# A change to a kernel

A Trainium2 kernel in Tile. Each change is traced through the code before it is run; then its result is given, and at the end why.

## The inputs

From the reference program:

~~~python
kernel_name = 'mk_gnn_resnorm_d1_gnn_r8_658456'
_drawn_inputs = setup_inputs
def setup_inputs(seed: int=0):
    np.random.seed(seed)
    _w = jnp.asarray
    def _rec_inputs():
        import jax
        import jax.numpy as jnp
        _gk = jax.random.key(seed)
        x = -0.0005121 + 1.001 * jax.random.normal(jax.random.fold_in(_gk, 1), (12500, 64), jnp.float32)
        src = jax.random.randint(jax.random.fold_in(_gk, 2), (400000,), 0, 12500, jnp.int32)
        dst = jnp.minimum((12500 * jax.random.uniform(jax.random.fold_in(_gk, 3), (400000,)) ** 2.0).astype(jnp.int32), 99999)
        _o = jnp.argsort(dst, stable=True)
        src = src[_o]
        dst = dst[_o]
        edge_attr_64 = -9.77346e-05 + 0.999888 * jax.random.normal(jax.random.fold_in(_gk, 12), (400000, 64), jnp.float32)
        return (x, src, dst, edge_attr_64)
    x, src, dst, edge_attr_64 = _rec_inputs()
    def _L0_gnn_setup():
        import jax, jax.numpy as jnp
        import numpy as np
        N_NODES = 6250
        N_EDGES = 100000
        NDIM_IN = 64
        EDIM = 64
        NDIM_OUT = 64
        key = jax.random.key(seed)
        ks = jax.random.split(key, 8)
        def xav(k, shape):
            fan_in, fan_out = (shape[0], shape[-1])
            std = np.sqrt(2.0) * np.sqrt(2.0 / (fan_in + fan_out))
            return jax.random.normal(k, shape, dtype=jnp.float32) * std
        return {'nfeats': jax.random.normal(ks[0], (N_NODES, NDIM_IN), dtype=jnp.float32), 'efeats': jax.random.normal(ks[1], (N_EDGES, EDIM), dtype=jnp.float32), 'W_ne': xav(ks[2], (NDIM_IN + EDIM, NDIM_OUT)), 'W_attn': xav(ks[3], (2 * NDIM_IN + EDIM, 1)), 'b_attn': jnp.zeros((1,), dtype=jnp.float32), 'W_out': xav(ks[4], (NDIM_IN + NDIM_OUT, NDIM_OUT)), 'src': jax.random.randint(ks[5], (N_EDGES,), 0, N_NODES, dtype=jnp.int64 if jax.config.jax_enable_x64 else jnp.int32), 'dst': jax.random.randint(ks[6], (N_EDGES,), 0, N_NODES, dtype=jnp.int64 if jax.config.jax_enable_x64 else jnp.int32)}
    _L0_gnn_all = _L0_gnn_setup()
    _L0_gnn_in = {k: v for k, v in _L0_gnn_all.items() if k in ('W_ne', 'W_attn', 'b_attn', 'W_out')}
    del _L0_gnn_all
    return {'x': x, 'src': src, 'dst': dst, 'edge_attr_64': edge_attr_64, 'L0_gnn_W_ne': _L0_gnn_in['W_ne'], 'L0_gnn_W_attn': _L0_gnn_in['W_attn'], 'L0_gnn_b_attn': _L0_gnn_in['b_attn'], 'L0_gnn_W_out': _L0_gnn_in['W_out']}
def setup_inputs(seed=0):
    import zlib
    import numpy as np
    out = dict(_drawn_inputs(seed))
    spreads = {}
    factors = {}
    for name, (base, spread) in spreads.items():
        noise = np.random.default_rng([zlib.crc32(name.encode()), seed]).standard_normal(out[name].shape)
        drawn = base * np.exp(spread * noise) if base else spread * noise
        out[name] = jnp.asarray(drawn.astype(out[name].dtype))
    for name, factor in factors.items():
        out[name] = (out[name] * factor).astype(out[name].dtype)
    return out
~~~

## The kernel

This version passes the check below.

~~~python
from contextlib import ExitStack
import concourse.bass as bass
import concourse.tile as tile
from concourse import mybir
from concourse.bass import ds
from concourse.masks import make_identity
from concourse._compat import with_exitstack
F32 = mybir.dt.float32
I32 = mybir.dt.int32
AF = mybir.ActivationFunctionType
OP = mybir.AluOpType
AX = mybir.AxisListType
P = 128
T = 4
GE = P * T
U = 16
LOOK = 4
SLOPE = 0.01
EPS = 1e-5
FAR = 2.0 ** 112
FLOOR = -1e31
@with_exitstack
def kernel_body(
    ctx: ExitStack,
    tc: tile.TileContext,
    x: bass.AP,
    dst: bass.AP,
    idx: bass.AP,
    edge: bass.AP,
    w_ne: bass.AP,
    w_attn: bass.AP,
    b_attn: bass.AP,
    w_out: bass.AP,
    out: bass.AP,
):
    nc = tc.nc
    N, D = x.shape
    E = edge.shape[0]
    NB = (N + P - 1) // P
    NFULL = N // P
    TAIL = N - NFULL * P
    NG = idx.shape[0]
    NSLOT = U + LOOK
    RW = D + 2
    AW = D + RW
    const = ctx.enter_context(tc.tile_pool(name="const", bufs=1))
    dram = ctx.enter_context(tc.tile_pool(name="dram", bufs=1, space=bass.MemoryType.DRAM))
    ident = const.tile([P, P], F32, name="ident")
    make_identity(nc, ident)
    attn = const.tile([P, 3 * D], F32, name="attn")
    nc.sync.dma_start(out=attn, in_=w_attn.rearrange("k o -> o k").to_broadcast([P, 3 * D]))
    b_col = const.tile([P, 1], F32, name="b_col")
    nc.sync.dma_start(out=b_col, in_=b_attn.unsqueeze(0).to_broadcast([P, 1]))
    wne = const.tile([P, D], F32, name="wne")
    nc.scalar.dma_start(out=wne[0:D, :], in_=w_ne[D:2 * D, :])
    nc.scalar.dma_start(out=wne[D:2 * D, :], in_=w_ne[0:D, :])
    wout = const.tile([D, 2, D], F32, name="wout")
    nc.scalar.dma_start(out=wout, in_=w_out.rearrange("(h k) o -> k h o", h=2))
    w_edge = attn[:, 2 * D:3 * D].unsqueeze(1)
    part = const.tile([P, 1], F32, name="part")
    nc.gpsimd.iota(part, pattern=[[0, 1]], base=0, channel_multiplier=1,
                   allow_small_or_imprecise_dtypes=True)
    blkbase = const.tile([P, NB + 1], F32, name="blkbase")
    nc.gpsimd.iota(blkbase, pattern=[[P, NB + 1]], base=0, channel_multiplier=0,
                   allow_small_or_imprecise_dtypes=True)
    negslot = const.tile([P, 1], F32, name="negslot")
    nc.vector.tensor_scalar(negslot, part, -FAR, None, op0=OP.mult)
    blk_col = const.tile([P, 1], F32, name="blk_col")
    nc.vector.tensor_scalar(blk_col, part, -float(NB), None, op0=OP.add)
    acc = const.tile([P, NB + 1, AW], F32, name="acc")
    nc.gpsimd.memset(acc, 0.0)
    st = const.tile([P, NB + 1, 3], F32, name="st")
    nc.vector.memset(st[:, :, 0:2], 0.0)
    nc.vector.memset(st[:, :, 2:3], FLOOR)
    table = dram.tile([NB * P, RW], F32, name="table")
    xt = const.tile([P, NB, RW], F32, name="xt")
    nc.vector.memset(xt[:, NFULL:NB, :], 0.0)
    nc.vector.memset(xt[:, :, D + 1:D + 2], 1.0)
    CB = 14
    with tc.tile_pool(name="pre", bufs=2) as pre:
        for c0 in range(0, NB, CB):
            c1 = min(c0 + CB, NB)
            f1 = min(c1, NFULL)
            n = c1 - c0
            if f1 > c0:
                nc.sync.dma_start(
                    out=xt[:, c0:f1, 0:D],
                    in_=x[c0 * P:f1 * P, :].rearrange("(b p) f -> p b f", p=P))
            if c1 > NFULL:
                nc.sync.dma_start(out=xt[0:TAIL, NFULL, 0:D], in_=x[NFULL * P:N, :])
            for k, to in ((0, xt[:, c0:c1, D]), (1, st[:, c0:c1, 0])):
                prod = pre.tile([P, CB, D], F32, name="prod")
                nc.vector.tensor_tensor(
                    prod[:, :n, :], xt[:, c0:c1, 0:D],
                    attn[:, k * D:(k + 1) * D].unsqueeze(1).to_broadcast([P, n, D]), op=OP.mult)
                nc.vector.tensor_reduce(to, prod[:, :n, :], axis=AX.X, op=OP.add)
            nc.scalar.dma_start(
                out=table[c0 * P:c1 * P, :].rearrange("(b p) f -> p b f", p=P),
                in_=xt[:, c0:c1, :])
    nc.vector.tensor_scalar(st[:, 0:NB, 0], st[:, 0:NB, 0], b_col, None, op0=OP.add)
    nc.vector.tensor_scalar(st[:, 0:NB, 1], st[:, 0:NB, 0], SLOPE, None, op0=OP.mult)
    first_k = const.tile([P, 1], F32, name="first_k")
    end_k = const.tile([P, 1], F32, name="end_k")
    off_col = const.tile([P, 1], F32, name="off_col")
    total = const.tile([1, 1], I32, name="total")
    NJ = (NG + P - 1) // P
    NGF = E // GE
    with tc.tile_pool(name="rng", bufs=1) as rng, \
            tc.tile_pool(name="rngp", bufs=1, space=bass.MemoryType.PSUM) as rngp:
        dg = rng.tile([P, NJ, GE], I32, name="dg")
        gmin = rng.tile([P, NJ], F32, name="gmin")
        gmax = rng.tile([P, NJ], F32, name="gmax")
        nc.vector.memset(gmin, 1e9)
        nc.vector.memset(gmax, -1e9)
        j1 = NGF // P
        rest = NGF - j1 * P
        nc.sync.dma_start(out=dg[:, 0:j1, :],
                          in_=dst[0:j1 * P * GE].rearrange("(j p e) -> p j e", p=P, e=GE))
        nc.sync.dma_start(out=dg[0:rest, j1, :],
                          in_=dst[j1 * P * GE:NGF * GE].rearrange("(p e) -> p e", e=GE))
        n_last = rest
        if NG > NGF:
            nc.sync.dma_start(out=dg[rest:rest + 1, j1, :], in_=dst[E - GE:E].unsqueeze(0))
            n_last = rest + 1
        for op, to in ((OP.min, gmin), (OP.max, gmax)):
            nc.vector.tensor_reduce(to[:, 0:j1], dg[:, 0:j1, :], axis=AX.X, op=op)
            nc.vector.tensor_reduce(to[0:n_last, j1:j1 + 1], dg[0:n_last, j1:j1 + 1, :], axis=AX.X, op=op)
        pmin = rngp.tile([P, NJ, P], F32, name="pmin")
        pmax = rngp.tile([P, NJ, P], F32, name="pmax")
        for j in range(NJ):
            nc.tensor.transpose(pmin[:, j, :], gmin[:, j:j + 1].to_broadcast([P, P]), ident)
            nc.tensor.transpose(pmax[:, j, :], gmax[:, j:j + 1].to_broadcast([P, P]), ident)
        lo = rng.tile([P, 1], F32, name="lo")
        hi = rng.tile([P, 1], F32, name="hi")
        nc.vector.tensor_scalar(lo, part, float(P), None, op0=OP.mult)
        nc.vector.tensor_scalar(hi, part, float(P), float(P - 1), op0=OP.mult, op1=OP.add)
        gno = rng.tile([P, NJ, P], F32, name="gno")
        nc.gpsimd.iota(gno, pattern=[[P, NJ], [1, P]], base=1, channel_multiplier=0,
                       allow_small_or_imprecise_dtypes=True)
        met = rng.tile([P, NJ, P], F32, name="met")
        mark = rng.tile([P, NJ, P], F32, name="mark")
        nc.vector.tensor_scalar(met, pmin, hi, None, op0=OP.is_le)
        nc.vector.scalar_tensor_tensor(met, pmax, lo, met, op0=OP.is_ge, op1=OP.mult)
        last = rng.tile([P, 1], F32, name="last")
        nfirst = rng.tile([P, 1], F32, name="nfirst")
        first = rng.tile([P, 1], F32, name="first")
        cnt = rng.tile([P, 1], F32, name="cnt")
        nc.vector.tensor_tensor(mark, met, gno, op=OP.mult)
        nc.vector.tensor_reduce(last, mark, axis=AX.XY, op=OP.max)
        nc.vector.tensor_scalar(gno, gno, -1.0, float(NG + 1), op0=OP.mult, op1=OP.add)
        nc.vector.tensor_tensor(mark, met, gno, op=OP.mult)
        nc.vector.tensor_reduce(nfirst, mark, axis=AX.XY, op=OP.max)
        nc.vector.tensor_scalar(first, nfirst, -1.0, float(NG), op0=OP.mult, op1=OP.add)
        nc.vector.tensor_sub(cnt, last, first)
        nc.vector.tensor_scalar(cnt, cnt, 0.0, None, op0=OP.max)
        ones = rng.tile([P, P], F32, name="ones")
        nc.gpsimd.memset(ones, 1.0)
        upto = rng.tile([P, P], F32, name="upto")
        nc.gpsimd.affine_select(out=upto, in_=ones, pattern=[[1, P]], compare_op=OP.is_ge,
                                fill=0.0, base=0, channel_multiplier=-1)
        pend = rngp.tile([P, 1], F32, name="pend")
        nc.tensor.matmul(pend, upto, cnt, start=True, stop=True)
        nc.vector.tensor_copy(end_k, pend)
        nc.vector.tensor_sub(first_k, end_k, cnt)
        nc.vector.tensor_sub(off_col, first, first_k)
        ptot = rngp.tile([1, 1], F32, name="ptot")
        nc.tensor.matmul(ptot, ones[:, 0:1], cnt, start=True, stop=True)
        nc.vector.tensor_copy(total, ptot)
    kk = const.tile([P, NSLOT], F32, name="kk")
    nc.gpsimd.iota(kk, pattern=[[1, NSLOT]], base=0, channel_multiplier=0,
                   allow_small_or_imprecise_dtypes=True)
    ent = const.tile([1, NSLOT, 4], I32, name="ent")
    ent_next = const.tile([1, NSLOT, 4], I32, name="ent_next")
    nc.vector.memset(ent_next, 0)
    ring_idx = [const.tile([P, 2 * T], I32, name=f"ring_idx{u}") for u in range(U)]
    ring = [const.tile([P, T, AW], F32, name=f"ring{u}") for u in range(U)]
    work = ctx.enter_context(tc.tile_pool(name="work", bufs=2))
    tiny = ctx.enter_context(tc.tile_pool(name="tiny", bufs=4))
    def entries(psum, to):
        hit = tiny.tile([P, NSLOT], F32, name="hit")
        nc.vector.tensor_scalar(hit, kk, end_k, None, op0=OP.is_lt)
        nc.vector.scalar_tensor_tensor(hit, kk, first_k, hit, op0=OP.is_ge, op1=OP.mult)
        pe = psum.tile([1, 2, 64], F32, name="pe", bufs=1)
        nc.tensor.matmul(pe[:, 0, 0:NSLOT], off_col, hit, start=True, stop=True)
        nc.tensor.matmul(pe[:, 1, 0:NSLOT], blk_col, hit, start=True, stop=True)
        grp = tiny.tile([1, NSLOT], F32, name="grp")
        nc.vector.tensor_tensor(grp, kk[0:1, :], pe[:, 0, 0:NSLOT], op=OP.add)
        nc.vector.tensor_scalar(grp, grp, float(NG - 1), None, op0=OP.min)
        nc.vector.tensor_copy(to[:, :, 0], grp)
        nc.vector.tensor_scalar(to[:, :, 1], grp, float(GE), float(E - GE), op0=OP.mult, op1=OP.min)
        nc.vector.tensor_scalar(to[:, :, 2], pe[:, 1, 0:NSLOT], float(NB), None, op0=OP.add)
    within = "the entries are clamped where they are made"
    def load(i, u):
        g, e0 = (
            nc.values_load(ent[0:1, i, c:c + 1], engines=(mybir.EngineType.SP,), min_val=0,
                           max_val=m, skip_runtime_bounds_check_because=within)
            for c, m in ((0, NG - 1), (1, E - GE)))
        nc.sync.dma_start(out=ring_idx[u], in_=idx[ds(g, 1)].rearrange("o p c -> (o p) c"))
        nc.sync.dma_start(out=ring[u][:, :, 0:D],
                          in_=edge[ds(e0, GE), :].rearrange("(p t) f -> p t f", t=T))
        for t in range(T):
            nc.gpsimd.indirect_dma_start(
                out=ring[u][:, t, D:AW], out_offset=None, in_=table[:, :],
                in_offset=bass.IndirectOffsetOnAxis(ap=ring_idx[u][:, t:t + 1], axis=0))
    def scores(psum, i):
        xi, z = ring_idx[i], ring[i]
        b = nc.values_load(ent[0:1, i, 2:3], engines=(mybir.EngineType.DVE,), min_val=0,
                           max_val=NB, skip_runtime_bounds_check_because=within)
        dcol = tiny.tile([P, T], F32, name="dcol")
        nc.vector.tensor_scalar(dcol, xi[:, T:2 * T], blkbase[:, ds(b, 1)], None, op0=OP.subtract)
        pd = psum.tile([P, T, P], F32, name="pd")
        for t in range(T):
            nc.tensor.transpose(pd[:, t, :], dcol[:, t:t + 1].to_broadcast([P, P]), ident)
        pen = work.tile([P, T, P], F32, name="pen")
        nc.scalar.activation(pen, pd, AF.Abs, bias=negslot, scale=FAR)
        prod = work.tile([P, T, D], F32, name="prod")
        nc.vector.tensor_tensor(prod, z[:, :, 0:D], w_edge.to_broadcast([P, T, D]), op=OP.mult)
        s = tiny.tile([P, T], F32, name="s")
        nc.vector.tensor_reduce(s, prod, axis=AX.X, op=OP.add)
        nc.vector.tensor_tensor(s, s, z[:, :, 2 * D], op=OP.add)
        psc = psum.tile([P, T, P], F32, name="psc")
        for t in range(T):
            nc.tensor.transpose(psc[:, t, :], s[:, t:t + 1].to_broadcast([P, P]), ident)
        return b, pd, pen, psc
    def maxima(b, pd, pen, psc):
        m = work.tile([P, T, P], F32, name="m")
        gm = tiny.tile([P, 1], F32, name="gm")
        nc.vector.tensor_tensor_reduce(
            m.rearrange("p t e -> p (t e)"), psc.rearrange("p t e -> p (t e)"),
            pen.rearrange("p t e -> p (t e)"), 1.0, -3e38, OP.subtract, OP.max, gm)
        sb = st[:, ds(b, 1), :].rearrange("p o c -> p (o c)")
        y = tiny.tile([P, 1], F32, name="y")
        nc.vector.tensor_tensor(y, gm, sb[:, 0:1], op=OP.add)
        top = tiny.tile([P, 1], F32, name="top")
        nc.vector.scalar_tensor_tensor(top, y, SLOPE, y, op0=OP.mult, op1=OP.max)
        nc.vector.tensor_tensor(top, top, sb[:, 2:3], op=OP.max)
        bias = tiny.tile([P, 3], F32, name="bias")
        nc.vector.tensor_scalar(bias, sb, top, None, op0=OP.subtract)
        nc.vector.tensor_copy(sb[:, 2:3], top)
        nc.scalar.activation(pd, m, AF.Exp, bias=bias[:, 0:1])
        low = work.tile([P, T, P], F32, name="low")
        nc.scalar.activation(low, m, AF.Exp, bias=bias[:, 1:2], scale=SLOPE)
        corr = tiny.tile([P, 1], F32, name="corr")
        nc.scalar.activation(corr, bias[:, 2:3], AF.Exp)
        return low, corr
    def weights(psum, pd, low):
        w = work.tile([P, T, P], F32, name="w")
        nc.vector.tensor_tensor(w, pd, low, op=OP.max)
        pw = psum.tile([P, T, P], F32, name="pw")
        for t in range(T):
            nc.tensor.transpose(pw[:, t, :], w[:, t, :], ident)
        wt = work.tile([P, T, P], F32, name="wt")
        nc.scalar.activation(wt, pw, AF.Copy)
        return wt
    def sums(psum, i, b, corr, wt):
        pg = psum.tile([P, AW], F32, name="pg", bufs=1)
        for t in range(T):
            nc.tensor.matmul(pg, wt[:, t, :], ring[i][:, t, :], start=(t == 0), stop=(t == T - 1))
        return b, corr, pg
    def add(b, corr, pg):
        ab = acc[:, ds(b, 1), :].rearrange("p o c -> p (o c)")
        nc.vector.scalar_tensor_tensor(ab, ab, corr, pg, op0=OP.mult, op1=OP.add)
    with tc.tile_pool(name="psum", bufs=2, space=bass.MemoryType.PSUM) as psum:
        entries(psum, ent_next)
        nc.vector.tensor_copy(ent, ent_next)
        for i in range(LOOK):
            load(i, i)
        n_items = nc.values_load(total[0:1, 0:1], min_val=1, max_val=NB * NG,
                                 skip_runtime_bounds_check_because=within)
        with tc.For_i(0, n_items, U):
            nc.vector.tensor_scalar(kk, kk, float(U), None, op0=OP.add)
            entries(psum, ent_next)
            with tc.manual_schedule():
                ahead = scores(psum, 0)
                weighed = summed = None
                for i in range(U):
                    load(i + LOOK, (i + LOOK) % U)
                    b, pd, pen, psc = ahead
                    low, corr = maxima(b, pd, pen, psc)
                    if i + 1 < U:
                        ahead = scores(psum, i + 1)
                    if summed is not None:
                        add(*summed)
                        summed = None
                    wt = weights(psum, pd, low)
                    if weighed is not None:
                        summed = sums(psum, *weighed)
                    weighed = (i, b, corr, wt)
                add(*summed)
                add(*sums(psum, *weighed))
            nc.vector.tensor_copy(ent, ent_next)
    with tc.tile_pool(name="fin", bufs=2) as fin, \
            tc.tile_pool(name="finp", bufs=2, space=bass.MemoryType.PSUM) as finp:
        NBC = 4
        for c0 in range(0, NB, NBC):
            n = min(NBC, NB - c0)
            bs = slice(c0, c0 + n)
            rden = fin.tile([P, NBC], F32, name="rden")
            nc.vector.tensor_scalar(rden[:, :n], acc[:, bs, AW - 1], 1e-30, None, op0=OP.max)
            nc.vector.reciprocal(rden[:, :n], rden[:, :n])
            gn = fin.tile([P, NBC, 2 * D], F32, name="gn")
            nc.vector.tensor_tensor(gn[:, :n, :], acc[:, bs, 0:2 * D],
                                    rden[:, :n].unsqueeze(2).to_broadcast([P, n, 2 * D]), op=OP.mult)
            pgt = finp.tile([P, NBC, P], F32, name="pgt")
            pxt = finp.tile([D, NBC, P], F32, name="pxt")
            for j in range(n):
                nc.tensor.transpose(pgt[:, j, :], gn[:, j, :], ident)
                nc.tensor.transpose(pxt[:, j, :], xt[:, c0 + j, 0:D], ident)
            gt = fin.tile([P, NBC, P], F32, name="gt")
            nc.scalar.activation(gt[:, :n, :], pgt[:, :n, :], AF.Copy)
            xtt = fin.tile([D, NBC, P], F32, name="xtt")
            nc.scalar.activation(xtt[:, :n, :], pxt[:, :n, :], AF.Copy)
            pz = finp.tile([D, NBC, P], F32, name="pz")
            nc.tensor.matmul(pz[:, :n, :], wne, gt[:, :n, :], start=True, stop=True)
            zt = fin.tile([D, NBC, P], F32, name="zt")
            nc.vector.tensor_copy(zt[:, :n, :], pz[:, :n, :])
            po = finp.tile([P, NBC, D], F32, name="po")
            for j in range(n):
                nc.tensor.matmul(po[:, j, :], xtt[:, j, :], wout[:, 0, :], start=True, stop=False)
                nc.tensor.matmul(po[:, j, :], zt[:, j, :], wout[:, 1, :], start=False, stop=True)
            yv = fin.tile([P, NBC, D], F32, name="yv")
            nc.vector.scalar_tensor_tensor(yv[:, :n, :], po[:, :n, :], 0.0, xt[:, bs, 0:D],
                                           op0=OP.max, op1=OP.add)
            stat = fin.tile([P, 2, NBC], F32, name="stat")
            nc.vector.tensor_reduce(stat[:, 0, :n], yv[:, :n, :], axis=AX.X, op=OP.add)
            nc.vector.tensor_scalar(stat[:, 0, :n], stat[:, 0, :n], 1.0 / D, None, op0=OP.mult)
            nc.vector.tensor_tensor(yv[:, :n, :], yv[:, :n, :],
                                    stat[:, 0, :n].unsqueeze(2).to_broadcast([P, n, D]),
                                    op=OP.subtract)
            sq = fin.tile([P, NBC, D], F32, name="sq")
            nc.scalar.activation(sq[:, :n, :], yv[:, :n, :], AF.Square)
            nc.vector.tensor_reduce(stat[:, 1, :n], sq[:, :n, :], axis=AX.X, op=OP.add)
            nc.vector.tensor_scalar(stat[:, 1, :n], stat[:, 1, :n], 1.0 / D, EPS,
                                    op0=OP.mult, op1=OP.add)
            nc.scalar.activation(stat[:, 1, :n], stat[:, 1, :n], AF.Sqrt)
            nc.vector.reciprocal(stat[:, 1, :n], stat[:, 1, :n])
            nc.vector.tensor_tensor(yv[:, :n, :], yv[:, :n, :],
                                    stat[:, 1, :n].unsqueeze(2).to_broadcast([P, n, D]),
                                    op=OP.mult)
            f1 = min(c0 + n, NFULL)
            if f1 > c0:
                nc.sync.dma_start(
                    out=out[c0 * P:f1 * P, :].rearrange("(b p) f -> p b f", p=P),
                    in_=yv[:, 0:f1 - c0, :])
            if c0 + n > NFULL:
                nc.sync.dma_start(out=out[NFULL * P:N, :], in_=yv[0:TAIL, NFULL - c0, :])
def _groups(src, dst):
    import numpy as np
    n = src.shape[0]
    full = n // GE
    def rows(a):
        return a[:full * GE].reshape(full, P, T)
    parts = [np.concatenate([rows(src), rows(dst)], axis=2)]
    if n > full * GE:
        held = np.full(full * GE - (n - GE), -1, dst.dtype)
        last = np.concatenate([held, dst[full * GE:]])
        parts.append(np.concatenate([src[n - GE:].reshape(1, P, T), last.reshape(1, P, T)], axis=2))
    return np.ascontiguousarray(np.concatenate(parts, axis=0))
def kernel(x, src, dst, edge_attr_64, L0_gnn_W_ne, L0_gnn_W_attn, L0_gnn_b_attn, L0_gnn_W_out):
    import numpy as np
    import concourse.bacc as bacc
    from concourse.bass_utils import run_bass_kernel_spmd
    src, dst = np.asarray(src), np.asarray(dst)
    arrays = {
        "x": np.asarray(x),
        "dst": dst,
        "idx": _groups(src, dst),
        "edge": np.asarray(edge_attr_64),
        "w_ne": np.asarray(L0_gnn_W_ne),
        "w_attn": np.asarray(L0_gnn_W_attn),
        "b_attn": np.asarray(L0_gnn_b_attn),
        "w_out": np.asarray(L0_gnn_W_out),
    }
    nc = bacc.Bacc("TRN2", target_bir_lowering=False, num_devices=1)
    maps, args = {}, []
    for name, a in arrays.items():
        a = np.ascontiguousarray(a)
        maps[f"in_{name}_dram"] = a
        args.append(nc.dram_tensor(f"in_{name}_dram", a.shape, mybir.dt.from_np(a.dtype),
                                   kind="ExternalInput").ap())
    args.append(nc.dram_tensor("out_0_dram", arrays["x"].shape, F32, kind="ExternalOutput").ap())
    with tile.TileContext(nc) as tc:
        kernel_body(tc, *args)
    r = run_bass_kernel_spmd(nc, [maps], core_ids=[0])
    return r.results[0]["out_0_dram"]
~~~

## The check

Each version is built for the chip and then run in the instruction-level simulator with its race detector on. The run must end, and the outputs must be finite and agree with the reference within bounds. A version can fail by a data race, a semaphore race, a deadlock, NaN or inf, wrong values, a read of memory that it has not written, or a refusal by the build. The simulator fills memory that was never written with NaN and refuses most reads of bytes that still belong to an earlier tile. Tile gives a tile its slot at its first write; tiles of one tag take their slots in the order in which the code first writes them, while other ready work may be reordered; a deadlock over slots is found when the kernel is built. The race detector takes semaphore waits and drains, with what follows from them, as order. Queue order serves between TensorE's matmuls and transposes, except in the row-tile case below; on another engine it does not order a compute instruction's write after an earlier compute instruction's read, whatever the distance. It also counts as data races, when nothing orders them, two engines on one PSUM bank and 32-partition quadrant, reads included; two matmuls from different row tiles of one tiling mode into one bank and quadrant; and two Pool instructions in which different Q7 cores both read or both write the same 16 partitions, the cores being counted from each operand's start partition. A wait on an engine's compute instruction covers its earlier compute instructions. Most reads of SBUF or PSUM bytes last written under another tensor's name are refused, padding included.

## Change 1, to the kernel above

~~~diff
--- before.py
+++ after.py
@@ -19,20 +19,466 @@
 EPS = 1e-5
 FAR = 2.0 ** 112
 FLOOR = -1e31
-@with_exitstack
-def kernel_body(
-    ctx: ExitStack,
-    tc: tile.TileContext,
-    x: bass.AP,
-    dst: bass.AP,
-    idx: bass.AP,
-    edge: bass.AP,
-    w_ne: bass.AP,
-    w_attn: bass.AP,
-    b_attn: bass.AP,
-    w_out: bass.AP,
-    out: bass.AP,
-):
+S = 48
+BG = 32
+SG = 4
+HQ = 4
+EW = 65
+ZB = 11
+HB = 9
+NBC = 4
+BF16 = mybir.dt.bfloat16
+EngineType = mybir.EngineType
+def sorted_path(ctx, tc, x, dst, idx, edge, w_ne, w_attn, b_attn, w_out, out, flag):
+    nc = tc.nc
+    N, D = x.shape
+    E = edge.shape[0]
+    NB = (N + P - 1) // P
+    NFULL = N // P
+    TAIL = N - NFULL * P
+    NG = idx.shape[0]
+    REST = E - (NG - 1) * GE
+    RP = REST // T
+    assert REST == P and NG % BG
+    within = "a destination is a node"
+    const = ctx.enter_context(tc.tile_pool(name="const", bufs=1))
+    dram = ctx.enter_context(tc.tile_pool(name="dram", bufs=1, space=bass.MemoryType.DRAM))
+    ident = const.tile([P, P], F32, name="ident")
+    make_identity(nc, ident)
+    ones_row = const.tile([1, P], F32, name="ones_row")
+    nc.vector.memset(ones_row, 1.0)
+    order = const.tile([P, P], F32, name="order")
+    nc.vector.tensor_copy(order.rearrange("k (g h) -> k h g", h=HQ),
+                          ident.rearrange("k (h g) -> k h g", h=HQ))
+    attn = const.tile([P, 3 * D], F32, name="attn")
+    b_col = const.tile([P, 1], F32, name="b_col")
+    wne = const.tile([P, D], F32, name="wne")
+    wout = const.tile([D, 2, D], F32, name="wout")
+    slots = const.tile([P, S], F32, name="slots")
+    nc.gpsimd.iota(slots, pattern=[[1, S]], base=0, channel_multiplier=0,
+                   allow_small_or_imprecise_dtypes=True)
+    w_edge = attn[:, 2 * D:3 * D].unsqueeze(1)
+    w_src = attn[:, 0:D].unsqueeze(1)
+    acc = const.tile([P, N + S], F32, name="acc")
+    table = dram.tile([NB * P, EW], F32, name="table")
+    early = dram.tile([NB * P, D], F32, name="early")
+    sdflat = dram.tile([NB * P + S], F32, name="sdflat")
+    d0i = const.tile([1, NG], I32, name="d0i")
+    d0b = const.tile([P, NG], F32, name="d0b")
+    worst = const.tile([P, 2], F32, name="worst")
+    loop = ExitStack()
+    chunks = loop.enter_context(tc.tile_pool(name="chunks", bufs=2))
+    feats = loop.enter_context(tc.tile_pool(name="feats", bufs=ZB))
+    psum = loop.enter_context(tc.tile_pool(name="psum", bufs=2, space=bass.MemoryType.PSUM))
+    def indices(g0, G):
+        raw = chunks.tile([BG, P * 2 * T], I32, name="raw", bufs=1)
+        if g0 + G < NG:
+            nc.sync.dma_start(out=raw[0:G], in_=idx[g0:g0 + G].rearrange("g p c -> g (p c)"))
+        else:
+            nc.vector.memset(raw, 0)
+            if G > 1:
+                nc.sync.dma_start(out=raw[0:G - 1], in_=idx[g0:g0 + G - 1].rearrange("g p c -> g (p c)"))
+            nc.sync.dma_start(out=raw[G - 1:G, 0:RP * 2 * T],
+                              in_=idx[NG - 1:NG, P - RP:P].rearrange("g p c -> g (p c)"))
+        nat = chunks.tile([BG, P * 2 * T], F32, name="nat", bufs=1)
+        nc.vector.tensor_copy(nat[0:G], raw[0:G])
+        pp = psum.tile([P, 2 * T, BG], F32, name="pp", bufs=1)
+        for c in range(2 * T):
+            nc.tensor.transpose(pp[:, c, 0:G], nat[0:G].rearrange("g (p c) -> g c p", c=2 * T)[:, c, :],
+                                ident[0:G, 0:G])
+        srcs = chunks.tile([P, T, BG], I32, name="srcs")
+        nc.vector.tensor_copy(srcs[:, :, 0:G], pp[:, 0:T, 0:G])
+        return srcs, pp
+    def slots_of(g0, G, pp):
+        drel = chunks.tile([P, T, BG], F32, name="drel")
+        nc.vector.tensor_tensor(drel[:, :, 0:G], pp[:, T:2 * T, 0:G],
+                                d0b[:, g0:g0 + G].unsqueeze(1).to_broadcast([P, T, G]), op=OP.subtract)
+        if g0 + G == NG:
+            nc.vector.memset(drel[RP:2 * RP, :, G - 1:G], -1.0)
+            nc.vector.memset(drel[2 * RP:P, :, G - 1:G], -1.0)
+        far = tiny.tile([P, 1], F32, name="far")
+        nc.vector.tensor_reduce(far, drel[:, :, 0:G], axis=AX.XY, op=OP.max)
+        nc.vector.tensor_tensor(worst[:, 0:1], worst[:, 0:1], far, op=OP.max)
+        return drel
+    def gather(g0, n, srcs, b0, plain):
+        z = feats.tile([P, SG, T, D + EW], F32, name="z")
+        whole = min(n, NG - 1 - g0)
+        for g in range(whole):
+            nc.sync.dma_start(out=z[:, g, :, 0:D],
+                              in_=edge[(g0 + g) * GE:(g0 + g + 1) * GE, :].rearrange("(p t) f -> p t f", t=T))
+        if whole < n:
+            nc.vector.memset(z[:, n - 1, :, 0:D], 0.0)
+            nc.sync.dma_start(out=z[0:RP, n - 1, :, 0:D],
+                              in_=edge[E - REST:E, :].rearrange("(p t) f -> p t f", t=T))
+        for g in range(n):
+            for t in range(T):
+                at = srcs[:, t, g0 + g - b0:g0 + g - b0 + 1]
+                nc.gpsimd.indirect_dma_start(
+                    out=z[:, g, t, D:2 * D] if plain else z[:, g, t, D:D + EW], out_offset=None,
+                    in_=x[:, :] if plain else table[:, :],
+                    in_offset=bass.IndirectOffsetOnAxis(ap=at, axis=0))
+        return z
+    def scores(g0, n, z, drel, b0, y, plain):
+        b = g0 - b0
+        wrow = tiny.tile([1, SG, S], F32, name="wrow")
+        _, vs = nc.values_load_multi_w_load_instructions(
+            d0i[0:1, g0:g0 + n], engines=(EngineType.SP,), min_val=0, max_val=N - 1,
+            skip_runtime_bounds_check_because=within)
+        for g in range(n):
+            nc.sync.dma_start(out=wrow[:, g, :], in_=sdflat[ds(vs[g], S)].unsqueeze(0))
+        win = psum.tile([P, SG, S], F32, name="win", bufs=1)
+        nc.tensor.matmul(win[:, 0:n, :], ones_row, wrow[:, 0:n, :], start=True, stop=True)
+        yb = y[:, :, b:b + n].rearrange("p t g -> p g t")
+        prod = work.tile([P, SG, T, D], F32, name="prod", bufs=1)
+        nc.vector.tensor_tensor(prod[:, 0:n], z[:, 0:n, :, 0:D],
+                                w_edge.unsqueeze(1).to_broadcast([P, n, T, D]), op=OP.mult)
+        nc.vector.tensor_reduce(yb, prod[:, 0:n], axis=AX.X, op=OP.add)
+        if plain:
+            nc.vector.tensor_tensor(prod[:, 0:n], z[:, 0:n, :, D:2 * D],
+                                    w_src.unsqueeze(1).to_broadcast([P, n, T, D]), op=OP.mult)
+            nc.vector.tensor_reduce(z[:, 0:n, :, 2 * D], prod[:, 0:n], axis=AX.X, op=OP.add)
+        nc.vector.tensor_tensor(yb, yb, z[:, 0:n, :, 2 * D], op=OP.add)
+        hot = work.tile([P, SG, T, S], BF16, name="hot", bufs=HB)
+        nc.vector.tensor_tensor(
+            hot[:, 0:n], slots.unsqueeze(1).unsqueeze(1).to_broadcast([P, n, T, S]),
+            drel[:, :, b:b + n].rearrange("p t g -> p g t").unsqueeze(3).to_broadcast([P, n, T, S]),
+            op=OP.is_equal)
+        at = work.tile([P, SG, T, D], F32, name="prod", bufs=1)[:, :, :, 0:S]
+        nc.vector.tensor_tensor(at[:, 0:n], hot[:, 0:n],
+                                win[:, 0:n].unsqueeze(2).to_broadcast([P, n, T, S]), op=OP.mult)
+        sdst = tiny.tile([P, SG, T], F32, name="sdst")
+        nc.vector.tensor_reduce(sdst[:, 0:n], at[:, 0:n], axis=AX.X, op=OP.add)
+        nc.vector.tensor_tensor(sdst[:, 0:n], sdst[:, 0:n], yb, op=OP.add)
+        nc.vector.scalar_tensor_tensor(yb, sdst[:, 0:n], SLOPE, sdst[:, 0:n], op0=OP.mult, op1=OP.max)
+        return hot
+    def to_row(col):
+        p = psum.tile([P, 3, P], F32, name="sm")[:, 0, :]
+        nc.tensor.matmul(p[0:1, :], col, order, start=True, stop=True)
+        return p[0:1, :]
+    def to_col(row):
+        by_row = tiny.tile([1, P], F32, name="by_row")
+        nc.vector.tensor_copy(by_row.rearrange("o (h g) -> o h g", h=HQ),
+                              row.rearrange("o (g h) -> o h g", h=HQ))
+        p = psum.tile([P, 3, P], F32, name="sm")[:, 0, :]
+        nc.tensor.matmul(p[:, 0:1], by_row, ones_row[:, 0:1], start=True, stop=True)
+        s = tiny.tile([P, 1], F32, name="col")
+        nc.vector.tensor_copy(s, p[:, 0:1])
+        return s
+    def neighbours(g0, G):
+        d3 = rows.tile([P, P + 2], I32, name="d3", bufs=2)
+        last = g0 + G == NG
+        if G < BG:
+            nc.vector.memset(d3, N)
+        n = G - 1 if last else G
+        for h in range(HQ):
+            r0 = 0
+            if g0 == 0 and h == 0:
+                nc.vector.memset(d3[0:1, 0:1], -1)
+                nc.sync.dma_start(out=d3[0:1, 1:P + 2], in_=dst[0:P + 1].unsqueeze(0))
+                r0 = 1
+            if n > r0:
+                at = dst[(g0 + r0) * GE + h * P - 1:(g0 + r0) * GE + h * P]
+                nc.sync.dma_start(out=d3[h * BG + r0:h * BG + n, :],
+                                  in_=bass.AP(at.tensor, at.offset, [[GE, n - r0], [1, P + 2]]))
+        if last:
+            nc.sync.dma_start(out=d3[n:n + 1, 0:P + 1], in_=dst[E - P - 1:E].unsqueeze(0))
+        return d3
+    def softmax(G, y, d3, carry, first):
+        R = HQ * G
+        far = rows.tile([P, P + 2], F32, name="far3")
+        nc.vector.tensor_scalar(far, d3, FAR, None, op0=OP.mult)
+        pf = rows.tile([P, P], F32, name="pf")
+        nc.vector.tensor_tensor(pf, far[:, 0:P], far[:, 1:P + 1], op=OP.subtract)
+        pb = rows.tile([P, P], F32, name="pb")
+        nc.vector.tensor_tensor(pb, far[:, 1:P + 1], far[:, 2:P + 2], op=OP.subtract)
+        same = rows.tile([P, P], F32, name="same")
+        nc.vector.tensor_scalar(same, pf, 0.0, None, op0=OP.is_ge)
+        up = tiny.tile([P, 1], F32, name="up")
+        nc.vector.tensor_reduce(up, pf, axis=AX.X, op=OP.max)
+        nc.vector.tensor_tensor(worst[:, 1:2], worst[:, 1:2], up, op=OP.max)
+        whole = tiny.tile([P, 3], F32, name="whole")
+        nc.vector.tensor_tensor(whole[:, 0:1], far[:, 0:1], far[:, P:P + 1], op=OP.subtract)
+        nc.vector.tensor_tensor(whole[:, 1:2], far[:, 1:2], far[:, P + 1:P + 2], op=OP.subtract)
+        nc.vector.tensor_scalar(whole[:, 2:3], whole[:, 0:1], 0.0, None, op0=OP.is_ge)
+        pw = psum.tile([P, 3, P], F32, name="sm")
+        for k in range(3):
+            nc.tensor.matmul(pw[0:1, k, :], whole[:, k:k + 1], order, start=True, stop=True)
+        rw = tiny.tile([1, 3, P], F32, name="rw", bufs=1)
+        nc.scalar.activation(rw, pw[0:1], AF.Copy)
+        er = rows.tile([P, T, P // T], F32, name="er")
+        nc.vector.transpose(er.rearrange("r t q -> r (t q)"), y.rearrange("p t g -> p (t g)"))
+        e = rows.tile([P, P], F32, name="e")
+        nc.scalar.activation(e.rearrange("r (q t) -> r q t", t=T), er.rearrange("r t q -> r q t"), AF.Copy)
+        s1 = rows.tile([P, P], F32, name="s1")
+        nc.vector.tensor_tensor_scan(s1, pf, e, FLOOR, OP.add, OP.max)
+        ends = to_row(s1[:, P - 1:P])
+        top = tiny.tile([1, P + 1], F32, name="top")
+        if first:
+            nc.vector.memset(top[:, 0:1], FLOOR)
+        else:
+            nc.vector.tensor_copy(top[:, 0:1], carry[0])
+        nc.vector.tensor_tensor_scan(top[:, 1:P + 1], rw[:, 0, :], ends, top[:, 0:1], OP.add, OP.max)
+        ini = to_col(top[:, 0:P])
+        s2 = rows.tile([P, P], F32, name="s2")
+        nc.vector.tensor_tensor_scan(s2, pf, e, ini, OP.add, OP.max)
+        def total(s, name):
+            b1 = rows.tile([P, P], F32, name="b1")
+            nc.vector.tensor_tensor_scan(b1[:, ::-1], pb[:, ::-1], s[:, ::-1], FLOOR, OP.add, OP.max)
+            begins = to_row(b1[:, 0:1])
+            rt = tiny.tile([1, P + 1], F32, name=f"rt_{name}")
+            nc.vector.memset(rt[:, R:P + 1], FLOOR)
+            nc.vector.tensor_tensor_scan(rt[:, 0:R][:, ::-1], rw[:, 1, 0:R][:, ::-1],
+                                         begins[:, 0:R][:, ::-1], FLOOR, OP.add, OP.max)
+            bi = to_col(rt[:, 1:P + 1])
+            b2 = rows.tile([P, P], F32, name=f"b2_{name}")
+            nc.vector.tensor_tensor_scan(b2[:, ::-1], pb[:, ::-1], s[:, ::-1], bi, OP.add, OP.max)
+            return rt, b2
+        rtm, mx = total(s2, "m")
+        dl = rows.tile([P, P], F32, name="dl")
+        nc.vector.tensor_tensor(dl, e, mx, op=OP.subtract)
+        ex = rows.tile([P, P], F32, name="ex")
+        nc.scalar.activation(ex, dl, AF.Exp)
+        nc.vector.tensor_tensor_scan(s1, same, ex, 0.0, OP.mult, OP.add)
+        ends = to_row(s1[:, P - 1:P])
+        den = tiny.tile([1, P + 1], F32, name="den")
+        if first:
+            nc.vector.memset(den[:, 0:1], 0.0)
+        else:
+            drop = tiny.tile([1, 1], F32, name="drop")
+            nc.vector.tensor_tensor(drop, top[:, 0:1], rtm[:, 0:1], op=OP.subtract)
+            nc.vector.tensor_scalar(drop, drop, 0.0, None, op0=OP.min)
+            nc.scalar.activation(drop, drop, AF.Exp)
+            nc.vector.tensor_tensor(den[:, 0:1], carry[1], drop, op=OP.mult)
+        nc.vector.tensor_tensor_scan(den[:, 1:P + 1], rw[:, 2, :], ends, den[:, 0:1], OP.mult, OP.add)
+        ini = to_col(den[:, 0:P])
+        nc.vector.tensor_tensor_scan(s2, same, ex, ini, OP.mult, OP.add)
+        rts, sm = total(s2, "s")
+        nc.vector.reciprocal(sm, sm)
+        al = rows.tile([P, T, P // T], F32, name="al")
+        nc.vector.tensor_tensor(al.rearrange("r t q -> r q t"), ex.rearrange("r (q t) -> r q t", t=T),
+                                sm.rearrange("r (q t) -> r q t", t=T), op=OP.mult)
+        alpha = rows.tile([P, T, BG], F32, name="alpha", bufs=2)
+        nc.vector.transpose(alpha.rearrange("p t g -> p (t g)"), al.rearrange("r t q -> r (t q)"))
+        fac = None
+        if not first:
+            fac1 = tiny.tile([1, 1], F32, name="fac1")
+            nc.vector.reciprocal(fac1, rts[:, 0:1])
+            nc.vector.tensor_tensor(fac1, fac1, den[:, 0:1], op=OP.mult)
+            pfac = psum.tile([P, 3, P], F32, name="sm")[:, 0, :]
+            nc.tensor.matmul(pfac[:, 0:1], ones_row, fac1, start=True, stop=True)
+            fac = tiny.tile([P, 1], F32, name="fac")
+            nc.vector.tensor_copy(fac, pfac[:, 0:1])
+        return alpha, fac, (top[:, R:R + 1], den[:, R:R + 1])
+    def aggregate(g0, n, z, hot, alpha, b0, fac):
+        b = g0 - b0
+        w = work.tile([P, SG, T, S], F32, name="w")
+        nc.vector.tensor_tensor(
+            w[:, 0:n], hot[:, 0:n],
+            alpha[:, :, b:b + n].rearrange("p t g -> p g t").unsqueeze(3).to_broadcast([P, n, T, S]),
+            op=OP.mult)
+        pg = psum.tile([P, SG, S], F32, name="pg")
+        for g in range(n):
+            for t in range(T):
+                nc.tensor.matmul(pg[:, g, :], z[:, g, t, 0:P], w[:, g, t, :], start=(t == 0), stop=(t == T - 1))
+        _, vs = nc.values_load_multi_w_load_instructions(
+            d0i[0:1, g0:g0 + n], engines=(EngineType.DVE,), min_val=0, max_val=N - 1,
+            skip_runtime_bounds_check_because=within)
+        for g in range(n):
+            if g == 0 and fac is not None:
+                a1 = acc[:, ds(vs[0], 1)]
+                nc.vector.tensor_scalar(a1, a1, fac, None, op0=OP.mult)
+            ag = acc[:, ds(vs[g], S)]
+            nc.vector.tensor_tensor(ag, ag, pg[:, g, :], op=OP.add)
+    sizes = []
+    left = NG
+    while left > 2 * BG:
+        sizes.append(BG)
+        left -= BG
+    while left > SG:
+        sizes.append(max(SG, (left // 2) // SG * SG))
+        left -= sizes[-1]
+    sizes.append(left)
+    first = indices(0, sizes[0])
+    nc.scalar.dma_start(out=d0i, in_=dst.rearrange("(o n) -> o n", o=1)[:, 0:E:GE])
+    nc.scalar.dma_start(out=attn, in_=w_attn.rearrange("k o -> o k").to_broadcast([P, 3 * D]))
+    nc.scalar.dma_start(out=b_col, in_=b_attn.unsqueeze(0).to_broadcast([P, 1]))
+    nc.scalar.dma_start(out=wne[0:D, :], in_=w_ne[D:2 * D, :])
+    nc.scalar.dma_start(out=wne[D:2 * D, :], in_=w_ne[0:D, :])
+    nc.scalar.dma_start(out=wout, in_=w_out.rearrange("(h k) o -> k h o", h=2))
+    ahead = [gather(0, min(SG, sizes[0]), first[0], 0, True)]
+    sd = const.tile([P, NB], F32, name="sd")
+    CB = 7
+    with tc.tile_pool(name="pre", bufs=2) as pre, \
+            tc.tile_pool(name="prep", bufs=1, space=bass.MemoryType.PSUM) as prep:
+        d0f = pre.tile([1, NG], F32, name="d0f", bufs=1)
+        nc.vector.tensor_copy(d0f, d0i)
+        for g0 in range(0, NG, 512):
+            n = min(512, NG - g0)
+            pb = prep.tile([P, 512], F32, name="pre")
+            nc.tensor.matmul(pb[:, :n], ones_row, d0f[:, g0:g0 + n], start=True, stop=True)
+            nc.scalar.activation(d0b[:, g0:g0 + n], pb[:, :n], AF.Copy)
+        for c0 in range(0, NB, CB):
+            c1 = min(c0 + CB, NB)
+            f1 = min(c1, NFULL)
+            n = c1 - c0
+            xt = pre.tile([P, CB, EW], F32, name="xt", bufs=3)
+            if c1 > NFULL:
+                nc.vector.memset(xt[:, NFULL - c0:NB - c0, :], 0.0)
+                nc.scalar.dma_start(out=xt[0:TAIL, NFULL - c0, 0:D], in_=x[NFULL * P:N, :])
+            if f1 > c0:
+                nc.scalar.dma_start(
+                    out=xt[:, 0:f1 - c0, 0:D],
+                    in_=x[c0 * P:f1 * P, :].rearrange("(b p) f -> p b f", p=P))
+            for k, to in ((0, xt[:, 0:n, D]), (1, sd[:, c0:c1])):
+                prod = pre.tile([P, CB, D], F32, name="prod")
+                nc.vector.tensor_tensor(
+                    prod[:, :n, :], xt[:, 0:n, 0:D],
+                    attn[:, k * D:(k + 1) * D].unsqueeze(1).to_broadcast([P, n, D]), op=OP.mult)
+                nc.vector.tensor_reduce(to, prod[:, :n, :], axis=AX.X, op=OP.add)
+            nc.scalar.dma_start(
+                out=table[c0 * P:c1 * P, :].rearrange("(b p) f -> p b f", p=P),
+                in_=xt[:, 0:n, :])
+        nc.vector.tensor_scalar(sd, sd, b_col, None, op0=OP.add)
+        psd = prep.tile([P, 512], F32, name="pre")[0:NB, 0:P]
+        nc.tensor.transpose(psd, sd, ident)
+        sdt = pre.tile([NB, P], F32, name="sdt", bufs=1)
+        nc.vector.tensor_copy(sdt, psd)
+        nc.scalar.dma_start(out=sdflat[0:NB * P].rearrange("(b p) -> b p", p=P), in_=sdt)
+        zero = pre.tile([1, S], F32, name="zero", bufs=1)
+        nc.vector.memset(zero, 0.0)
+        nc.scalar.dma_start(out=sdflat[NB * P:NB * P + S].unsqueeze(0), in_=zero)
+    work = loop.enter_context(tc.tile_pool(name="work", bufs=2))
+    rows = loop.enter_context(tc.tile_pool(name="rows", bufs=1))
+    tiny = loop.enter_context(tc.tile_pool(name="tiny", bufs=2))
+    nc.vector.memset(worst, 0.0)
+    nc.vector.memset(acc, 0.0)
+    def own_part(c0):
+        n = min(NBC, NB - c0)
+        xb = work.tile([P, NBC, D], F32, name="xb", bufs=1)
+        if c0 + n > NFULL:
+            nc.vector.memset(xb[:, n - 1, :], 0.0)
+            nc.scalar.dma_start(out=xb[0:TAIL, n - 1, :], in_=x[NFULL * P:N, :])
+        nf = min(n, NFULL - c0)
+        if nf:
+            nc.scalar.dma_start(out=xb[:, 0:nf, :],
+                                in_=x[c0 * P:(c0 + nf) * P, :].rearrange("(b p) f -> p b f", p=P))
+        xtt = work.tile([D, NBC, P], F32, name="xtt", bufs=1)
+        pxt = psum.tile([P, NBC, P], F32, name="own", bufs=1)
+        for j in range(n):
+            nc.tensor.transpose(pxt[0:D, j, :], xb[:, j, :], ident)
+        nc.scalar.activation(xtt[:, 0:n, :], pxt[0:D, 0:n, :], AF.Copy)
+        po = psum.tile([P, NBC, P], F32, name="own", bufs=1)[:, :, 0:D]
+        for j in range(n):
+            nc.tensor.matmul(po[:, j, :], xtt[:, j, :], wout[:, 0, :], start=True, stop=True)
+        xo = work.tile([P, NBC, D], F32, name="xo", bufs=1)
+        nc.scalar.activation(xo[:, 0:n, :], po[:, 0:n, :], AF.Copy)
+        nc.scalar.dma_start(out=early[c0 * P:(c0 + n) * P, :].rearrange("(b p) f -> p b f", p=P),
+                            in_=xo[:, 0:n, :])
+    with loop:
+        carry = None
+        own = 0
+        b0 = 0
+        srcs, pp = first
+        for k, G in enumerate(sizes):
+            drel = slots_of(b0, G, pp)
+            d3 = neighbours(b0, G)
+            y = rows.tile([P, T, BG], F32, name="y", bufs=2)
+            if G < BG:
+                nc.vector.memset(y[:, :, G:BG], 0.0)
+            parts = []
+            for g0 in range(b0, b0 + G, SG):
+                n = min(SG, b0 + G - g0)
+                z = ahead.pop() if ahead else gather(g0, n, srcs, b0, k == 0)
+                hot = scores(g0, n, z, drel, b0, y, k == 0)
+                parts.append((g0, n, z, hot))
+                if own < NB and k > 0:
+                    own_part(own)
+                    own += NBC
+            if k + 1 < len(sizes):
+                srcs, pp = indices(b0 + G, sizes[k + 1])
+            alpha, fac, carry = softmax(G, y, d3, carry, k == 0)
+            for g0, n, z, hot in parts:
+                aggregate(g0, n, z, hot, alpha, b0, fac if g0 == b0 else None)
+            b0 += G
+        while own < NB:
+            own_part(own)
+            own += NBC
+    finish_sorted(tc, x, out, acc, early, wne, wout, ident, worst, flag)
+def finish_sorted(tc, x, out, acc, early, wne, wout, ident, worst, flag):
+    nc = tc.nc
+    N, D = x.shape
+    NB = (N + P - 1) // P
+    NFULL = N // P
+    TAIL = N - NFULL * P
+    NBF = 8
+    with tc.tile_pool(name="fin", bufs=3) as fin, \
+            tc.tile_pool(name="finp", bufs=2, space=bass.MemoryType.PSUM) as finp:
+        bad = fin.tile([P, 2], F32, name="bad", bufs=1)
+        nc.vector.tensor_scalar(bad[:, 0:1], worst[:, 0:1], float(S - 1), None, op0=OP.is_gt)
+        nc.vector.tensor_scalar(bad[:, 1:2], worst[:, 1:2], 0.0, None, op0=OP.is_gt)
+        pbad = finp.tile([1, 2, P], F32, name="pbad", bufs=1)
+        for k in range(2):
+            nc.tensor.matmul(pbad[:, k, :], bad[:, k:k + 1], ident, start=True, stop=True)
+        some = fin.tile([1, 1], F32, name="some", bufs=1)
+        nc.vector.tensor_reduce(some, pbad, axis=AX.XY, op=OP.max)
+        nc.vector.tensor_copy(flag, some)
+        pwt = finp.tile([D, P], F32, name="pwt", bufs=1)
+        nc.tensor.transpose(pwt, wne, ident)
+        wt = fin.tile([D, P], F32, name="wt", bufs=1)
+        nc.vector.tensor_copy(wt, pwt)
+        pv = finp.tile([P, D], F32, name="pwt", bufs=1)
+        nc.tensor.matmul(pv, wt, wout[:, 1, :], start=True, stop=True)
+        both = fin.tile([P, D], F32, name="both", bufs=1)
+        nc.vector.tensor_copy(both, pv)
+        for c0 in range(0, NB, NBF):
+            n = min(NBF, NB - c0)
+            xb = fin.tile([P, NBF, D], F32, name="xb")
+            nf = min(n, NFULL - c0)
+            if n > nf:
+                nc.vector.memset(xb[:, n - 1, :], 0.0)
+                nc.scalar.dma_start(out=xb[0:TAIL, n - 1, :], in_=x[NFULL * P:N, :])
+            if nf:
+                nc.scalar.dma_start(out=xb[:, 0:nf, :],
+                                    in_=x[c0 * P:(c0 + nf) * P, :].rearrange("(b p) f -> p b f", p=P))
+            xo = fin.tile([P, NBF, D], F32, name="xo")
+            nc.sync.dma_start(out=xo[:, 0:n, :],
+                              in_=early[c0 * P:(c0 + n) * P, :].rearrange("(b p) f -> p b f", p=P))
+            po = finp.tile([P, NBF, D], F32, name="po")
+            for j in range(n):
+                k0 = (c0 + j) * P
+                m = min(P, N + S - k0)
+                nc.tensor.matmul(po[0:m, j, :], acc[:, k0:k0 + m], both, start=True, stop=True)
+            yv = fin.tile([P, NBF, D], F32, name="yv")
+            m = min(P, N + S - (c0 + n - 1) * P)
+            if m < P:
+                nc.vector.memset(yv[:, n - 1, :], 0.0)
+                nc.vector.tensor_tensor(yv[0:m, n - 1, :], po[0:m, n - 1, :], xo[0:m, n - 1, :], op=OP.add)
+                if n > 1:
+                    nc.vector.tensor_tensor(yv[:, :n - 1, :], po[:, :n - 1, :], xo[:, :n - 1, :], op=OP.add)
+            else:
+                nc.vector.tensor_tensor(yv[:, :n, :], po[:, :n, :], xo[:, :n, :], op=OP.add)
+            nc.vector.scalar_tensor_tensor(yv[:, :n, :], yv[:, :n, :], 0.0, xb[:, :n, :],
+                                           op0=OP.max, op1=OP.add)
+            stat = fin.tile([P, 2, NBF], F32, name="stat")
+            nc.vector.tensor_reduce(stat[:, 0, :n], yv[:, :n, :], axis=AX.X, op=OP.add)
+            nc.vector.tensor_scalar(stat[:, 0, :n], stat[:, 0, :n], 1.0 / D, None, op0=OP.mult)
+            nc.vector.tensor_tensor(yv[:, :n, :], yv[:, :n, :],
+                                    stat[:, 0, :n].unsqueeze(2).to_broadcast([P, n, D]), op=OP.subtract)
+            sq = fin.tile([P, NBF, D], F32, name="sq")
+            nc.scalar.activation(sq[:, :n, :], yv[:, :n, :], AF.Square)
+            nc.vector.tensor_reduce(stat[:, 1, :n], sq[:, :n, :], axis=AX.X, op=OP.add)
+            nc.vector.tensor_scalar(stat[:, 1, :n], stat[:, 1, :n], 1.0 / D, EPS, op0=OP.mult, op1=OP.add)
+            nc.scalar.activation(stat[:, 1, :n], stat[:, 1, :n], AF.Sqrt)
+            nc.vector.reciprocal(stat[:, 1, :n], stat[:, 1, :n])
+            nc.vector.tensor_tensor(yv[:, :n, :], yv[:, :n, :],
+                                    stat[:, 1, :n].unsqueeze(2).to_broadcast([P, n, D]), op=OP.mult)
+            if nf:
+                nc.sync.dma_start(
+                    out=out[c0 * P:(c0 + nf) * P, :].rearrange("(b p) f -> p b f", p=P),
+                    in_=yv[:, 0:nf, :])
+            if n > nf:
+                nc.sync.dma_start(out=out[NFULL * P:N, :], in_=yv[0:TAIL, n - 1, :])
+def general_path(ctx, tc, x, dst, idx, edge, w_ne, w_attn, b_attn, w_out, out):
     nc = tc.nc
     N, D = x.shape
     E = edge.shape[0]
@@ -344,6 +790,30 @@
                     in_=yv[:, 0:f1 - c0, :])
             if c0 + n > NFULL:
                 nc.sync.dma_start(out=out[NFULL * P:N, :], in_=yv[0:TAIL, NFULL - c0, :])
+@with_exitstack
+def kernel_body(
+    ctx: ExitStack,
+    tc: tile.TileContext,
+    x: bass.AP,
+    dst: bass.AP,
+    idx: bass.AP,
+    edge: bass.AP,
+    w_ne: bass.AP,
+    w_attn: bass.AP,
+    b_attn: bass.AP,
+    w_out: bass.AP,
+    out: bass.AP,
+):
+    nc = tc.nc
+    mark = ctx.enter_context(tc.tile_pool(name="mark", bufs=1))
+    flag = mark.tile([1, 1], I32, name="flag")
+    with ExitStack() as own:
+        sorted_path(own, tc, x, dst, idx, edge, w_ne, w_attn, b_attn, w_out, out, flag)
+    odd = nc.values_load(flag[0:1, 0:1], min_val=0, max_val=1,
+                         skip_runtime_bounds_check_because="it is zero or one")
+    with tc.If(odd > 0):
+        with ExitStack() as own:
+            general_path(own, tc, x, dst, idx, edge, w_ne, w_attn, b_attn, w_out, out)
 def _groups(src, dst):
     import numpy as np
     n = src.shape[0]
~~~

### Trace

1. The diff in order.
   - New constants: `S = 48`, `BG = 32`, `SG = 4`, `ZB = 11`, `HB = 9`.
   - New `sorted_path`: pools const, dram, chunks, feats, psum, pre, prep, work, rows, tiny; DRAM tiles `table`, `early`, `sdflat`; register-offset windows of `acc` and `sdflat`.
   - New `finish_sorted`: pools fin and finp, `flag`, and the output stores.
   - The old body becomes `general_path`.
   - New `kernel_body`: `flag`, `values_load`, `tc.If(odd > 0)`.

2. Sizes. N=12500, E=400000, NG=782, REST=400000-781·512=128, RP=32, NB=98, NFULL=97, TAIL=84. The assert holds (128=P, and 782 % 32 = 14). `sizes`: 23 chunks of 32 leave 46, then 20, 12, 4, 4, 4, 2. The sum is 736+46=782.

3. PSUM banks. `pp` takes 1, `win` 1, `sm` 2, `pg` 2, `own` 1, so 7; `prep` adds 1 for 8 while it is open. `own` is 4·128·4=2048 B, exactly a bank. finp needs `pbad` 1, `pwt` 1, `po` 2. Each fits.

4. SBUF in bytes.
   - const: acc 50192, d0i and d0b 6256, the rest about 3700, giving about 60150.
   - chunks: 4096+4096+1024+1024=10240.
   - feats: `z` 4·4·129·4=8256, times 11 is 90816.
   - work: prod 4096, hot 1536·9=13824, w 6144, xb+xtt+xo 4096, giving 28160.
   - rows: 13·512 plus d3, far3, alpha, y, about 10340.
   - tiny: about 9020.

   The sum is about 208730, against about 208 KiB on the Trainium skill's SBUF page. About 4 KiB is left with 32-byte rounding included. `pre` (about 12.9 KB) closes before work, rows and tiny open.

5. Can slots lock? A full chunk makes 8 `z` and 8 `hot`, held until `aggregate`. With 11 and 9 slots the chunk's 8 fit. The twelfth `z` waits for the first chunk's aggregates, which need only that chunk's own tiles. `at` reuses tag `prod` with one slot, but its first write follows `tensor_reduce(yb, prod...)`, or in the plain chunk the second reduce, the last reader. `pp` has one slot, and `slots_of` of chunk k precedes `indices` of k+1. No cycle appears.

6. Tail of indices. In the last chunk G=2: raw is zeroed, row 0 is loaded, and row 1 gets columns 0:256 from `idx[NG-1:NG, P-RP:P]`. `_groups` holds 384 repeated edges in the first 96 partitions, so 96:128 are the 128 fresh ones. Sources of partitions 32 and up are node 0, finite. `drel` is set to -1 over 32:64 and 64:128, so `hot` is zero there. In `z` the group's edge part is zeroed before 32 partitions are loaded. No byte is read unwritten.

7. Neighbours. For chunk 0, h=0, row 0 is -1 and `dst[0:129]`; rows 1 to 31 start at g·512-1. The largest strided read, g=780 and h=3, ends at 780·512+512=399872, inside E. With G<32 the whole of `d3` is N first. The last group writes only its h=0 row with 129 values; column 129 stays N, which ends the segment.

8. Does the 32×32 transpose give edge order? Block (h,t) sends y[32h+q, t, g] to er[32h+g, t, q]; `e` then holds q·4+t, and the edge number is h·128+q·4+t. Correct. `order` puts row h·32+g at place 4g+h, so a chunk ends at R=4G.

9. The scans. `pf` is 0 within a segment and at most -2^112 at a change; 12500·2^112 is about 6.5e37, finite in fp32. Products with zeros in the `order` matmul are finite. `s1` restarts each row, `top` carries across rows, and `s2` repeats with `ini`. Backwards, `rt[:, R:P+1]` is FLOOR before `to_col` reads it. Could padded rows of N disturb real ones? They may receive the forward carry, but in the last chunk `pb` from a real edge to N is hugely negative, and in every chunk the backward scan over rows covers only `rt[:, 0:R]` and starts at FLOOR, so nothing comes back. Padded `y` is zero or finite, and their sums are positive before `reciprocal`. No NaN arises.

10. The chunk boundary. `carry` is the old `top[R]` and `den[R]`; both tags have two slots, so the old one lives. `drop` is old maximum minus new, clamped at 0. `fac` = den0/rts0 rescales column d0 once. Where the chunk starts a new node, column d0 is still zero and rts0 is positive, so `fac` does no harm. Values agree.

11. Windows. `acc[:, ds(v, 48)]` ends at most at 12547, inside 12548; `sdflat` ends inside 98·128+48=12592, its last 48 set by `zero`. Overlapping windows are added by VectorE alone, under tile tracking. Where a window runs past its destinations it adds zeros.

12. Does a group's span stay under 48? With dst = 12500·u², the top end has 400000/(2·12500)=16 edges per node, so 512 edges span about 32 nodes, with small fluctuation. `worst` stays below 47 and `flag` becomes 0, so `general_path` is built but skipped. Its space is the passing version's plus the small flag, the other pools being closed by then.

13. Engine rules. Each `tensor_tensor` has at most one PSUM input: `win`, `pp`, `pg`, or `po` with SBUF `xo`. Scans take `ends` or `begins` from PSUM with `rw` in SBUF. `drel`, `hot` and broadcast patterns have three free dimensions. Gpsimd touches no PSUM. `hot` in bf16 is exactly 0 or 1, and the matmul operands `z` and `w` are both F32.

14. PSUM order. The `pg` groups are opened and closed one after another over disjoint columns, so one start does not spoil an open sum. `sm` mixes K=128 and K=1 matmuls, but in different tiles: a slot is reused only after its VectorE or ScalarE read. `own` likewise passes through the copy to `xtt`.

15. Finish. The last block starts at 12416 and m=min(128,132)=128, so the `m < P` branch is never taken. `acc` rows are edge then x, matching `wne`. `both` is wne·wout[1], legitimate since nothing nonlinear stood between. `own_part` covers all 98 blocks in chunks 1 to 4, so `early` is written before it is read.

16. Forecast: no fault was found. The riskiest access is the carried rescale with register-held windows of `acc`; it is closed by `nc.vector.tensor_scalar(a1, a1, fac, ...)`, which runs on the same tracked tile before the adds. What remains is the narrow SBUF margin and builder acceptance of the multi-load and reversed patterns.

Verdict before the run: it passes the check (chance of passing: 77 in 100).

### Result

The version passed the check. It also gave the right result on a Trainium2 chip.

## Why change 1 passed

A near version was refused by the build:

~~~text
ValueError: Not enough space for pool "work" with 48 kb per partition, max_allocated=0 in MemoryType.SB. There was 38.25 kb per partition left
  Pool allocated at kernel.py:72
  line 853, in kernel: kernel_body(tc, *args)
~~~

From that version to this one (the hunks that bear on the fault; 12 others are left out):

~~~diff
--- before.py
+++ after.py
@@ -22,9 +22,9 @@
 S = 48
 BG = 32
-SG = 8
+SG = 4
 HQ = 4
 EW = 65
-ZB = 6
-HB = 6
+ZB = 11
+HB = 9
 NBC = 4
 BF16 = mybir.dt.bfloat16
@@ -70,10 +70,7 @@
     chunks = loop.enter_context(tc.tile_pool(name="chunks", bufs=2))
     feats = loop.enter_context(tc.tile_pool(name="feats", bufs=ZB))
-    work = loop.enter_context(tc.tile_pool(name="work", bufs=2))
-    rows = loop.enter_context(tc.tile_pool(name="rows", bufs=1))
-    tiny = loop.enter_context(tc.tile_pool(name="tiny", bufs=2))
     psum = loop.enter_context(tc.tile_pool(name="psum", bufs=2, space=bass.MemoryType.PSUM))
     def indices(g0, G):
-        raw = chunks.tile([BG, P * 2 * T], I32, name="raw")
+        raw = chunks.tile([BG, P * 2 * T], I32, name="raw", bufs=1)
         if g0 + G < NG:
             nc.sync.dma_start(out=raw[0:G], in_=idx[g0:g0 + G].rearrange("g p c -> g (p c)"))
@@ -147,5 +144,5 @@
             drel[:, :, b:b + n].rearrange("p t g -> p g t").unsqueeze(3).to_broadcast([P, n, T, S]),
             op=OP.is_equal)
-        at = work.tile([P, SG, T, S], F32, name="at", bufs=1)
+        at = work.tile([P, SG, T, D], F32, name="prod", bufs=1)[:, :, :, 0:S]
         nc.vector.tensor_tensor(at[:, 0:n], hot[:, 0:n],
                                 win[:, 0:n].unsqueeze(2).to_broadcast([P, n, T, S]), op=OP.mult)
@@ -351,4 +348,7 @@
         nc.vector.memset(zero, 0.0)
         nc.scalar.dma_start(out=sdflat[NB * P:NB * P + S].unsqueeze(0), in_=zero)
+    work = loop.enter_context(tc.tile_pool(name="work", bufs=2))
+    rows = loop.enter_context(tc.tile_pool(name="rows", bufs=1))
+    tiny = loop.enter_context(tc.tile_pool(name="tiny", bufs=2))
     nc.vector.memset(worst, 0.0)
     nc.vector.memset(acc, 0.0)
~~~

SBUF was the likeliest break. The near version's `work` at `SG = 8`, `HB = 6` adds up to the message's figure: prod 8192, hot 6·3072, at 6144, w 2·6144, and xb, xtt, xo 4096 make 49152 B, or 48 KiB, against 38.25 KiB left. The rule, that pools open together must fit a partition, is the message's; the Trainium skill's SBUF page gives about 208 KiB usable.

Three edits close it.
- `SG = 4` with `ZB = 11`, `HB = 9` takes feats from 99072 to 90816 B and hot from 18432 to 13824.
- `raw` with `bufs=1` saves 4096.
- `at` under `name="prod"` shares prod's slot, so `work` is 28160.

The message's remainder puts the pools other than chunks and feats at about 60416 B. Adding chunks 10240, feats 90816, work 28160, rows about 10336 and tiny about 9024 gives about 209,000 of about 212,800.

The late opening of `work`, `rows` and `tiny` also carries weight: `pre` needs about 12900 B, more than the roughly 4000 left, and it is closed by then. The variant with only the new sizes was not run. The shared prod slot is safe because the last `tensor_reduce` that reads `prod` (the one into `yb`, or in the plain chunk the one into `z[:, 0:n, :, 2 * D]`) comes before `at` is written.

The trace in hindsight. The forecast was right. Step 4 decided it: the pools recount to about 4 KiB free, with `pre` closed before `work`, `rows` and `tiny` open. Step 5 closed the reuse of prod's slot and the 11 and 9 slots.

Recounted: 782 groups as 23·32+46, the d3 read ending at 399872, 12500·2^112 near 6.5e37, m=128 in the last block, and 25 `own_part` calls over chunks 1 to 4. 

The doubts left in step 16, the narrow SBUF margin and builder acceptance of the multi-load and reversed patterns, are settled by the pass; the chip run confirms the values. Step 12 rests on an estimate of the drawn destinations.

To carry over. When a kernel gains a path with many pools, add up the bytes per partition of the pools open at the same moment, counting slots per tag, and note which scratch pool closes before the next opens.
